# A change to a kernel

A Trainium2 kernel in raw Bass for eight cores. Each change is traced through the code before it is run; then its result is given, and at the end why.

## The inputs

From the reference program:

~~~python
kernel_name = 'mk_sandwich_d1_jaxref_1024_fff1e0'
def setup_inputs(seed: int = 0):
    np.random.seed(seed)
    _w = jnp.asarray
    def _L0_attn_setup():
        import jax, jax.numpy as jnp
        import numpy as np
        DIM_Q = 1024
        DIM_K = 1024
        DIM_V = 1024
        OUT_DIM = 1024
        B, N = (4, 2048)
        def _layer_norm(h, gamma, beta, eps=1e-05):
            mu = jnp.mean(h, axis=-1, keepdims=True)
            var = jnp.mean(jnp.square(h - mu), axis=-1, keepdims=True)
            return (h - mu) * jax.lax.rsqrt(var + eps) * gamma + beta
        key = jax.random.key(seed)
        ks = jax.random.split(key, 8)
        s_in = 1.0 / np.sqrt(DIM_Q)
        s_v = 1.0 / np.sqrt(DIM_V)
        return {'x': jax.random.normal(ks[0], (B, N, DIM_Q), dtype=jnp.float32), 'Wq': jax.random.normal(ks[1], (DIM_Q, DIM_K), dtype=jnp.float32) * s_in, 'Wk': jax.random.normal(ks[2], (DIM_Q, DIM_K), dtype=jnp.float32) * s_in, 'Wv': jax.random.normal(ks[3], (DIM_Q, DIM_V), dtype=jnp.float32) * s_in, 'Wfc': jax.random.normal(ks[4], (DIM_V, OUT_DIM), dtype=jnp.float32) * s_v, 'bfc': jax.random.normal(ks[5], (OUT_DIM,), dtype=jnp.float32) * 0.02, 'gamma': jnp.ones((DIM_V,), dtype=jnp.float32), 'beta': jnp.zeros((DIM_V,), dtype=jnp.float32)}
    _L0_attn_in = _L0_attn_setup()
    def _L0_ffn_setup():
        import jax, jax.numpy as jnp
        import numpy as np
        B, S, D = (8, 4096, 1024)
        E, R, K = (6, 16, 2)
        key = jax.random.key(seed)
        ks = jax.random.split(key, 9)
        sc = 0.02
        return {'x': jax.random.normal(ks[0], (B, S, D), jnp.float32), 'base_W': jax.random.normal(ks[1], (D, D), jnp.float32) * sc, 'base_b': jax.random.normal(ks[2], (D,), jnp.float32) * sc, 'shared_A': jax.random.normal(ks[3], (R, D), jnp.float32) * sc, 'shared_B': jax.random.normal(ks[4], (D, R), jnp.float32) * sc, 'routed_A': jax.random.normal(ks[5], (E, R, D), jnp.float32) * sc, 'routed_B': jax.random.normal(ks[6], (E, D, R), jnp.float32) * sc, 'router_W': jax.random.normal(ks[7], (E, D), jnp.float32) * sc, 'router_b': jax.random.normal(ks[8], (E,), jnp.float32) * sc}
    _L0_ffn_in = _L0_ffn_setup()
    _d = {
        "L0_attn_x": _L0_attn_in["x"],
        "L0_attn_Wq": _L0_attn_in["Wq"],
        "L0_attn_Wk": _L0_attn_in["Wk"],
        "L0_attn_Wv": _L0_attn_in["Wv"],
        "L0_attn_Wfc": _L0_attn_in["Wfc"],
        "L0_attn_bfc": _L0_attn_in["bfc"],
        "L0_attn_gamma": _L0_attn_in["gamma"],
        "L0_attn_beta": _L0_attn_in["beta"],
        "L0_ffn_base_W": _L0_ffn_in["base_W"],
        "L0_ffn_base_b": _L0_ffn_in["base_b"],
        "L0_ffn_shared_A": _L0_ffn_in["shared_A"],
        "L0_ffn_shared_B": _L0_ffn_in["shared_B"],
        "L0_ffn_routed_A": _L0_ffn_in["routed_A"],
        "L0_ffn_routed_B": _L0_ffn_in["routed_B"],
        "L0_ffn_router_W": _L0_ffn_in["router_W"],
        "L0_ffn_router_b": _L0_ffn_in["router_b"],
    }
    _x0 = _d["L0_attn_x"]
    _d["L0_attn_x"] = jax.random.normal(jax.random.fold_in(jax.random.key(seed), 1), (4, 8192, 1024), dtype=_x0.dtype)
    del _x0
    return _d
~~~

## The kernel

This version passes the check below. Parts that the changes do not touch are left out, as marked.

~~~python
import numpy as np
import concourse.bass as bass
import concourse.mybir as mybir
from concourse.bass_utils import run_bass_kernel_spmd
from contextlib import ExitStack
F32 = mybir.dt.float32
BF16 = mybir.dt.bfloat16
AF = mybir.ActivationFunctionType
ALU = mybir.AluOpType
AX = mybir.AxisListType
D = 1024
NCH = 8
SEQ = 8192
NBATCH = 4
NCORE = 8
GQ = 256
NG = 16
KT = 512
NKV = SEQ // KT
EPS = 1e-5
SCALE = 1.0 / 32.0
EXPB = -64.0
RING = 4
PTRING = 8
LAG = 2
XS = 3
XB = 3
NS = 118
NH = 113
ITEMS = []
for _c in range(NCH):
    ITEMS += [("wq", _c), ("wk", _c)]
ITEMS += [("x", t) for t in range(8)]
ITEMS += [("wv", c) for c in range(NCH)]
ITEMS += [("wf", c) for c in range(NCH)]
ITEMS += [("bw", c) for c in range(NCH)]
ITEMS += [("lb", 0)]
ITEMS += [("x", t) for t in range(8, 64)]
NTH = {it: n for n, it in enumerate(ITEMS)}
EPI = [["h0"], ["h1"], ["h2"], ["h3"], ["ss"], ["a0"], ["a1"], ["v0"], [],
       ["x0", "a2"], ["n0", "a3"], ["r0", "v1"], ["m0"], ["x1", "t0"],
       ["n1"], ["r1"], ["m1"], ["t1"], ["s"], ["gt"], [], ["w"], ["f0"],
       ["f1", "u0"], [], ["o0", "f2"], ["f3", "u1"], [], ["o1"]]
HELD = range(1, len(EPI) - EPI.index(["f0"]))
def kbs_of(g):
    kbs = list(range(g + 1))
    return kbs[::-1] if g % 2 == 1 else kbs
def diag(g, ms):
    return kbs_of(g)[ms // 4] == g
def half(g, ms):
    return diag(g, ms) and ms % 4 >= 2
def x_entries(tiles):
    n = len(tiles)
    out = []
    for k in range(n + 3):
        e = []
        for lag, st in ((3, "pt"), (2, "pb"), (1, "pr"), (0, "pa")):
            if 0 <= k - lag < n:
                e.append((st, 0, tiles[k - lag]))
        out.append(e)
    return out
def w_entries(items):
    n = len(items)
    out = []
    for k in range(n + 1):
        e = []
        if k >= 1:
            e.append(("wd", 0, items[k - 1]))
        if k < n:
            e.append(("ws", 0, items[k]))
        out.append(e)
    return out
def prep_of(g):
    nth = lambda k: [NTH[k, c] for c in range(NCH)]
    if g == 0:
        return (x_entries(list(range(4, 8))) + w_entries(nth("wv"))
                + w_entries(nth("wf")) + [[("cb", 0, 0)]])
    if g == 1:
        return (w_entries(nth("bw") + [NTH["lb", 0]])
                + x_entries(list(range(8, 12))))
    if g == 2:
        return x_entries(list(range(12, 20)))
    if g + 2 < NG:
        return x_entries(list(range(4 * g + 8, 4 * g + 12)))
    return []
def schedule():
    out = []
    for c in range(2 * NCH):
        out.append(("pc", 0, c))
    out.append(("A0", 0, 0))
    xe = x_entries(list(range(4)))
    for k in range(8):
        out.append(("A1", 0, k))
        if k < len(xe):
            out.extend(xe[k])
    out.append(("xh", 0, 0))
    for j in range(4):
        out.append(("q", 0, j))
    epi = []
    for g in range(NG):
        m_all = 4 * (g + 1)
        prep = prep_of(g)
        steps = list(range(0 if g == 0 else LAG, m_all))
        ne, npr = len(epi), len(prep)
        for n, ms in enumerate(steps):
            out.append(("S", g, ms))
            if ms >= 1 and diag(g, ms - 1):
                out.append(("mk", g, ms - 1))
            if ms >= LAG:
                out.append(("AV", g, ms - LAG))
            while epi and (ne - len(epi)) * len(steps) < ne * (n + 1):
                out.extend(epi.pop(0))
            held = epi and len(epi) in HELD
            while (prep and not held
                   and (npr - len(prep)) * len(steps) < npr * (n + 1)):
                out.extend(prep.pop(0))
        if diag(g, m_all - 1):
            out.append(("mk", g, m_all - 1))
        if g + 1 < NG:
            out.append(("xh", g + 1, 0))
            out.append(("q", g + 1, 0))
        out.append(("AV", g, m_all - 2))
        if g + 1 < NG:
            out.append(("q", g + 1, 1))
        out.append(("AV", g, m_all - 1))
        out.append(("rb", g, 0))
        out.append(("fin", g, 0))
        if g + 1 < NG:
            out.append(("q", g + 1, 2))
            out.append(("q", g + 1, 3))
            for ms in range(LAG):
                out.append(("S", g + 1, ms))
                if ms and diag(g + 1, ms - 1):
                    out.append(("mk", g + 1, ms - 1))
        epi = [[(s, g, 0) for s in turn] for turn in EPI]
    for turn in epi:
        out.extend(turn)
    return out
ORDER = schedule()
MBASE = [sum(4 * (k + 1) for k in range(g)) for g in range(NG)]
BANKS = ("S0", "S1", "O0", "O1", "O2", "O3", "E0", "E1")
A1_BANKS = ("S0", "S1", "O0", "O1", "O2", "O3", "S0", "S1")
ONE_E = ("q", "h0", "h1", "h2", "h3", "ss", "a0", "a1", "a2", "a3", "t0",
# ... lines 144 to 146 left out
    use, ebank, turn = {}, {}, 0
    for tag in ORDER:
        stage, g, ms = tag
# ... lines 150 to 159 left out
        elif stage in ONE_E:
# ... lines 161 to 169 left out
USE, EBANK = bank_uses()
def kv_loads():
    cache, used, count = {}, {}, [0] * RING
    loads, where = [], {}
    def slot(kb, future):
        for s, k in cache.items():
            if k == kb:
                return s
        if len(cache) < RING:
            s = len(cache)
        else:
            def nxt(k):
                return future.index(k) if k in future else 10 ** 9
            s = max(cache, key=lambda sl: nxt(cache[sl]))
        cache[s] = kb
        loads.append((kb, s, used.get(s, 0)))
        count[s] += 1
        return s
    for g in range(NG):
        kbs = kbs_of(g)
        slot_of = {kb: slot(kb, kbs) for kb in kbs[:RING - 1]}
        for ms in range(4 * (g + 1)):
            kbi, sbi = ms // 4, ms % 4
            if sbi == 0 and kbi + RING - 2 <= g:
                k2 = kbs[kbi + RING - 2]
                slot_of[k2] = slot(k2, kbs[max(0, kbi - 1):])
            s = slot_of[kbs[kbi]]
            where[g, ms] = (s, count[s])
            used[s] = MBASE[g] + ms + 1
    return loads, where
KV_LOADS, KV_AT = kv_loads()
MASKS = {}
for _tag in ORDER:
    if _tag[0] == "mk":
        MASKS[_tag[1], _tag[2]] = len(MASKS) + 1
def build():
    nc = bass.Bass("TRN2", target_bir_lowering=False,
# ... lines 207 to 209 left out
    def din(name, shape):
        dr[name] = nc.dram_tensor(name, shape, F32, kind="ExternalInput").ap()
# ... lines 212 to 223 left out
    out = nc.dram_tensor("out", [NG, 2, 128, D], F32,
                         kind="ExternalOutput").ap()
    kscr = nc.dram_tensor("kscr", [NKV, 128, NCH * KT], BF16,
                          kind="Internal").ap()
    vscr = nc.dram_tensor("vscr", [NKV, 128, 4 * D], BF16,
                          kind="Internal").ap()
    st = ExitStack()
    with st:
        def sb(name, shape, dt):
            return st.enter_context(nc.sbuf_tensor("s_" + name, shape, dt))
        def sem(name):
            return st.enter_context(nc.semaphore(name))
        psS = [st.enter_context(nc.psum_tensor(f"psS{b}", [128, 512], F32))
               for b in range(2)]
        psO = st.enter_context(nc.psum_tensor("psO", [128, 2048], F32))
        psE = st.enter_context(nc.psum_tensor("psE", [128, 1024], F32))
        wa = sb("wa", [128, NCH * D], BF16)
        wv = sb("wv", [128, NCH * D], BF16)
        wfc = sb("wfc", [128, NCH * D], BF16)
        bw = sb("bw", [128, NCH * D], BF16)
        ktile = sb("ktile", [128, RING * NCH * KT], BF16)
        vtile = sb("vtile", [128, RING * 4 * D], BF16)
        xh = sb("xh", [128, 2 * NCH * GQ], BF16)
        qp = sb("qp", [128, 2 * NCH * GQ], BF16)
        ptb = sb("ptb", [128, PTRING * GQ], BF16)
        acc = sb("acc", [128, 2 * GQ], F32)
        rinv = sb("rinv", [128, GQ], F32)
        tmp = sb("tmp", [128, 512], F32)
        xs = sb("xs", [128, XS * D], F32)
# ... lines 253 to 256 left out
        xk = sb("xk", [128, 2 * D], BF16)
        ks = sb("ks", [128, 2 * D], BF16)
# ... lines 259 to 262 left out
        lb = sb("lb", [128, D], BF16)
# ... lines 264 to 279 left out
        full = {b: sem(f"full_{b}") for b in BANKS}
        free = {b: sem(f"free_{b}") for b in BANKS}
        con = sem("consts")
        small_in = sem("small_in")
        bfc_in = sem("bfc_in")
# ... lines 285 to 291 left out
        prs_rdy = sem("prs_rdy")
        xk_rdy = sem("xk_rdy")
        ks_rdy = sem("ks_rdy")
        vst_out = [sem(f"vst_out{b}") for b in range(2)]
        kst_out = [sem(f"kst_out{b}") for b in range(2)]
        k_in = [sem(f"k_in{s}") for s in range(RING)]
        v_in = [sem(f"v_in{s}") for s in range(RING)]
        xh_in = [sem(f"xh_in{b}") for b in range(2)]
        xb_in = [sem(f"xb_in{b}") for b in range(XB)]
        mask_done = sem("mask_done")
        av_done = sem("av_done")
# ... lines 303 to 316 left out
        out_done = [sem(f"out_done{b}") for b in range(XB)]
        def bank_of(b):
            n = int(b[1])
            if b[0] == "S":
                return psS[n][:]
            return (psO if b[0] == "O" else psE)[:, n * 512:(n + 1) * 512]
        def pt_ap(m, lo=0):
            off = (m % PTRING) * GQ
            return ptb[:, off + lo:off + GQ]
        def xs_ap(n):
            return xs[:, (n % XS) * D:(n % XS + 1) * D]
        def xb_ap(g, qb):
            s = (2 * g + qb) % XB
            return xb[:, s * D:(s + 1) * D]
        def q_view(buf, g, c):
            o = (g % 2) * NCH * GQ
            return buf[:, o:o + NCH * GQ].rearrange(
                "p (s c q) -> p s c q", s=2, c=NCH)[:, :, c, :]
        def eb(tag):
            b = EBANK[tag]
            return psE[:, b * 512:(b + 1) * 512], f"E{b}"
        def after(tag, b):
            return USE[tag + (b,)] + 1
        with nc.Block() as block:
            @block.sync
            def _(e):
                seen = set()
                for kb, s, used in KV_LOADS:
                    if kb not in seen:
                        seen.add(kb)
                        for b in range(2):
                            e.wait_ge(kst_out[b], 16 * 2 * (kb + 1))
                            e.wait_ge(vst_out[b], 16 * 2 * (kb + 1))
                    if used:
                        e.wait_ge(av_done, used)
                    e.dma_start(
                        out=ktile[:, s * NCH * KT:(s + 1) * NCH * KT],
                        in_=kscr[kb]).then_inc(k_in[s], 16)
                    e.dma_start(
                        out=vtile[:, s * 4 * D:(s + 1) * 4 * D],
                        in_=vscr[kb]).then_inc(v_in[s], 16)
                for b in range(XB):
                    e.wait_ge(out_done[b], 16 * len(range(b, 2 * NG, XB)))
            @block.gpsimd
            def _(e):
                srcs = {"wq": "wqt", "wk": "wkt", "wv": "wv", "wf": "wfc",
                        "bw": "basewt", "x": "xkv"}
                def load(n):
                    if n >= len(ITEMS):
                        return
                    kind, c = ITEMS[n]
                    if n >= XS:
                        e.wait_ge(xs_free[n % XS], n // XS)
                    if kind == "lb":
                        e.dma_start(out=xs_ap(n)[0:NH, :],
                                    in_=dr["lb"]).then_inc(xs_in[n % XS], 16)
                    else:
                        e.dma_start(out=xs_ap(n),
                                    in_=dr[srcs[kind]][c]).then_inc(
                                        xs_in[n % XS], 16)
# ... lines 377 to 381 left out
                for o, i in ((wsm[:].rearrange("p (c o) -> p c o", o=NS),
# ... lines 383 to 387 left out
                             (rb12[:], dr["rb12"])):
                    e.dma_start(out=o, in_=i).then_inc(small_in, 16)
                for tag in ORDER:
                    stage, g, ms = tag
                    if stage in ("pc", "wd"):
                        load(ms + XS)
                    elif stage == "pb":
                        load(NTH["x", ms] + XS)
                        e.wait_ge(xk_rdy, ms + 1)
                        o = (ms % 2) * D
                        e.dma_start(
                            out=vscr[ms // 4][:, (ms % 4) * D:
                                              (ms % 4 + 1) * D],
                            in_=xk[:, o:o + D]).then_inc(vst_out[ms % 2],
                                                        16)
                    elif stage == "pt":
                        e.wait_ge(ks_rdy, ms + 1)
                        o = (ms % 2) * D
                        e.dma_start(
                            out=kscr[ms // 4][:, (ms % 4) * D:
                                              (ms % 4 + 1) * D],
                            in_=ks[:, o:o + D]).then_inc(kst_out[ms % 2],
                                                        16)
                    elif stage == "xh":
                        for b in range(2):
                            e.wait_ge(kst_out[b], 16 * 2 * (g + 1))
                        if g >= 2:
                            b = eb(("h3", g - 2, 0))[1]
                            e.wait_ge(full[b], after(("h3", g - 2, 0), b))
                        o = (g % 2) * NCH * GQ
                        e.dma_start(
                            out=xh[:, o:o + NCH * GQ].rearrange(
                                "p (s d) -> p s d", s=2),
                            in_=kscr[g].rearrange(
                                "p (s t d) -> p s t d", s=2, t=2)[:, :, 0, :],
                        ).then_inc(xh_in[g % 2], 16)
                    elif stage == "h0":
                        for qb in range(2):
                            n = 2 * g + qb
                            if n >= XB:
                                e.wait_ge(out_done[n % XB], 16 * (n // XB))
                            e.dma_start(out=xb_ap(g, qb),
                                        in_=dr["xq"][n]).then_inc(
# ... lines 431 to 437 left out
                for b in range(XB):
                    e.wait_ge(out_done[b], 16 * len(range(b, 2 * NG, XB)))
            @block.scalar
            def _(e):
                e.wait_ge(con, 1)
                for tag in ORDER:
# ... lines 444 to 486 left out
                    elif stage == "pr":
# ... lines 488 to 494 left out
                        if ms >= 2:
                            e.wait_ge(xk_rdy, ms - 1)
                        e.activation(out=sc_a[:, 2 + ms % 2:3 + ms % 2],
                                     in_=sc_a[:, 0:1], func=AF.Exp,
                                     scale=-0.5).then_inc(prs_rdy, 1)
                    elif stage == "pt":
                        bank, b = eb(tag)
                        e.wait_ge(full[b], after(tag, b))
                        if ms >= 2:
                            e.wait_ge(kst_out[ms % 2], 16 * (ms // 2))
                        o = (ms % 2) * D
                        e.activation(out=ks[:, o:o + D],
                                     in_=bank.bitcast(BF16),
                                     func=AF.Copy).then_inc(free[b], 1)
                        e.drain()
                        e.activation(out=sc_a[0:1, 30:31], in_=cst[0:1, 0:1],
                                     func=AF.Copy).then_inc(ks_rdy, 1)
                    elif stage == "q":
                        bank, b = eb(tag)
                        e.wait_ge(full[b], after(tag, b))
                        if g >= 2 and ms == 0:
                            e.wait_ge(av_done, MBASE[g - 1])
                        o = (g % 2) * NCH * GQ + ms * 512
                        e.activation(out=qp[:, o:o + 512], in_=bank,
# ... lines 519 to 634 left out
            def _(e):
# ... lines 636 to 640 left out
                e.memset(cbc[:], 0.0)
                e.drain()
                e.engine_nop().then_inc(con, 1)
                e.wait_ge(bfc_in, 16)
                e.wait_ge(small_in, 16 * 6)
                for tag in ORDER:
                    stage, g, ms = tag
                    if stage == "pc":
# ... lines 649 to 731 left out
                    elif stage == "pb":
                        n = NTH["x", ms]
                        o = (ms % 2) * 14
                        e.wait_ge(prs_rdy, ms + 1)
                        if ms >= 2:
                            e.wait_ge(vst_out[ms % 2], 16 * (ms // 2))
                            t2 = ("pt", 0, ms - 2)
                            b2 = eb(t2)[1]
                            e.wait_ge(full[b2], after(t2, b2))
                        e.tensor_scalar(
                            out=xk[:, (ms % 2) * D:(ms % 2 + 1) * D],
                            in0=xs_ap(n), scalar1=st_p[:, o + 12:o + 13],
                            scalar2=sc_a[:, 2 + ms % 2:3 + ms % 2],
                            op0=ALU.subtract, op1=ALU.mult).then_inc(
                                xs_free[n % XS], 1)
                        e.drain()
                        e.engine_nop().then_inc(xk_rdy, 1)
                    elif stage == "mk":
                        m = MBASE[g] + ms
                        b = f"S{m % 2}"
                        lo = 128 if ms % 4 >= 2 else 0
                        e.wait_ge(free[b], after(("S", g, ms), b))
                        pt = pt_ap(m)[:, lo:lo + 128]
                        e.tensor_mul(
                            out=pt, in0=pt,
                            in1=masks[:, (ms % 2) * 128:(ms % 2 + 1) * 128],
                        ).then_inc(mask_done, 1)
# ... lines 759 to 782 left out
                    elif stage == "fin":
                        e.drain()
                        e.wait_ge(av_done, MBASE[g] + 4 * (g + 1))
                        o = (g % 2) * NCH * GQ
                        y4 = xh[:, o:o + NCH * GQ].rearrange(
                            "p (s c q) -> p c s q", s=2, c=NCH)
                        for k in range(4):
                            if k:
                                e.drain()
                            e.tensor_mul(
# ... lines 793 to 795 left out
                                in1=rinv[:].unsqueeze(1).broadcast_to(
                                    [128, 2, GQ])).then_inc(free[f"O{k}"], 1)
                            e.drain()
                            y = y4[:, 2 * k:2 * k + 2]
# ... lines 800 to 804 left out
                    elif stage in ("a0", "a1", "a2", "a3"):
# ... lines 806 to 815 left out
                        e.scalar_tensor_tensor(
                            out=av[:, hh], in0=bank,
                            scalar=sc_a[:, 6 + qb:7 + qb], in1=cbc[:, hh],
                            op0=ALU.mult, op1=ALU.add).then_inc(free[b], 1)
                    elif stage in ("x0", "x1"):
                        qb = int(stage[1])
                        n = 2 * g + qb
                        e.wait_ge(ra_rdy, n + 1)
                        e.wait_ge(xb_in[n % XB], 16 * (n // XB + 1))
                        e.drain()
                        e.scalar_tensor_tensor(
                            out=xb_ap(g, qb), in0=av[:],
                            scalar=sc_a[:, 10 + qb:11 + qb], in1=xb_ap(g, qb),
                            op0=ALU.mult, op1=ALU.add).then_inc(x1_done, 1)
                    elif stage in ("n0", "n1"):
                        qb = int(stage[1])
# ... lines 832 to 920 left out
                    elif stage in ("o0", "o1"):
# ... lines 922 to 924 left out
                        for h in range(2):
# ... lines 926 to 928 left out
                            e.scalar_tensor_tensor(
                                out=x, in0=bank,
                                scalar=sc_a[:, 22 + qb:23 + qb], in1=x,
                                op0=ALU.mult, op1=ALU.add).then_inc(
                                    free[b], 1)
                            e.drain()
                            e.engine_nop().then_inc(out_rdy, 1)
            @block.tensor
            def _(e):
                def claim(tag, b):
                    if USE[tag + (b,)]:
                        e.wait_ge(free[b], USE[tag + (b,)])
                e.wait_ge(con, 1)
                e.wait_ge(small_in, 16 * 6)
                for tag in ORDER:
                    stage, g, ms = tag
                    if stage == "A0":
# ... lines 946 to 971 left out
                    elif stage == "cb":
                        e.wait_ge(wgt_rdy, 16)
                        for h in range(2):
                            b = f"E{h}"
                            claim(tag, b)
                            e.matmul(out=bank_of(b), lhsT=onesf[:],
                                     rhs=cbc[:, h * 512:(h + 1) * 512],
                                     start=True, stop=True).then_inc(
                                         full[b], 1)
                    elif stage == "pt":
                        bank, b = eb(tag)
                        e.wait_ge(xk_rdy, ms + 1)
                        claim(tag, b)
                        o = (ms % 2) * D
                        for c in range(NCH):
                            mm = e.transpose(
                                out=bank.bitcast(BF16)[
                                    :, c * 128:(c + 1) * 128],
                                in_=xk[:, o + c * 128:o + (c + 1) * 128],
                                identity=identb[:])
                        mm.then_inc(full[b], 1)
                    elif stage == "q":
                        bank, b = eb(tag)
                        if ms == 0:
                            e.wait_ge(xh_in[g % 2], 16 * (g // 2 + 1))
                            if g == 0:
                                for k in range(6, 8):
                                    b2 = A1_BANKS[k]
# ... lines 1000 to 1006 left out
                        for j in range(2):
                            for c in range(NCH):
                                o = c * D + (2 * ms + j) * 128
                                mm = e.matmul(
                                    out=bank[:, j * 256:(j + 1) * 256],
                                    lhsT=wa[:, o:o + 128],
                                    rhs=q_view(xh, g, c),
                                    start=c == 0, stop=c == NCH - 1)
                        mm.then_inc(full[b], 1)
                    elif stage == "S":
                        m = MBASE[g] + ms
                        b = f"S{m % 2}"
                        slot, nth = KV_AT[g, ms]
                        lo = 128 if half(g, ms) else 0
                        e.wait_ge(k_in[slot], 16 * nth)
                        if ms == 0:
                            for j in range(2, 4):
                                b2 = eb(("q", g, j))[1]
# ... lines 1025 to 1035 left out
                    elif stage == "AV":
                        m = MBASE[g] + ms
                        slot, nth = KV_AT[g, ms]
                        last = ms == 4 * (g + 1) - 1
                        lo = 128 if half(g, ms) else 0
                        e.wait_ge(v_in[slot], 16 * nth)
                        sb_ = f"S{m % 2}"
                        e.wait_ge(free[sb_], after(("S", g, ms), sb_))
                        if diag(g, ms):
# ... lines 1045 to 1056 left out
                    elif stage == "rb":
                        bank, b = eb(tag)
                        e.wait_ge(acc_done, MBASE[g] + 4 * (g + 1))
                        claim(tag, b)
                        e.matmul(out=bank[:, 0:256], lhsT=onesf[:],
                                 rhs=acc[:, (g % 2) * GQ:(g % 2 + 1) * GQ],
                                 start=True, stop=True).then_inc(full[b], 1)
                    elif stage in ("h0", "h1", "h2", "h3"):
                        i = int(stage[1])
# ... lines 1066 to 1070 left out
                        for j in range(2):
                            for c in range(NCH):
                                o = c * D + (2 * i + j) * 128
                                mm = e.matmul(
                                    out=bank[:, j * 256:(j + 1) * 256],
                                    lhsT=wv[:, o:o + 128],
                                    rhs=q_view(xh, g, c),
                                    start=c == 0, stop=c == NCH - 1)
                        mm.then_inc(full[b], 1)
                    elif stage == "ss":
# ... lines 1081 to 1147 left out
                    elif stage in ("f0", "f1", "f2", "f3"):
# ... lines 1149 to 1165 left out
                        e.matmul(out=bank,
                                 lhsT=whT[0:NH, qb * 128:(qb + 1) * 128],
                                 rhs=lb[0:NH, hh], start=False,
                                 stop=True).then_inc(full[b], 1)
    return nc
WN = {}
# ... lines 1172 to 1174 left out
def _layouts(inputs, core):
# ... lines 1176 to 1186 left out
        np.full((128, 128), float(p), dtype=np.float32)], axis=1)
# ... lines 1188 to 1191 left out
    return {
# ... lines 1193 to 1208 left out
        "rb12": f32(np.tile(f32(inputs["L0_ffn_router_b"]).reshape(1, 6),
# ... lines 1210 to 1213 left out
def kernel(**inputs):
    nc = build()
    in_maps = [_layouts(inputs, c) for c in range(NCORE)]
    res = run_bass_kernel_spmd(nc, in_maps, core_ids=list(range(NCORE)))
    outp = np.empty((NBATCH, SEQ // 128, 128, D), dtype=np.float32)
    for c in range(NCORE):
        b, p = c // 2, c % 2
        o = np.asarray(res.results[c]["out"]).reshape(NG * 2, 128, D)
        for g in range(NG):
            for u in range(2):
                outp[b, 4 * g + 2 * u + p] = o[2 * g + u]
    return outp.reshape(NBATCH, SEQ, D)
~~~

## The check

Each version is built for the chip and then run in the instruction-level simulator with its race detector on. The run must end, and the outputs must be finite and agree with the reference within bounds. A version can fail by a data race, a semaphore race, a deadlock, NaN or inf, wrong values, a read of memory that it has not written, or a refusal by the build. The simulator fills memory that was never written with NaN and refuses most reads of bytes that still belong to an earlier tile. The race detector takes semaphore waits and drains, with what follows from them, as order. Queue order serves between TensorE's matmuls and transposes, except in the row-tile case below; on another engine it does not order a compute instruction's write after an earlier compute instruction's read, whatever the distance. It also counts as data races, when nothing orders them, two engines on one PSUM bank and 32-partition quadrant, reads included; two matmuls from different row tiles of one tiling mode into one bank and quadrant; and two Pool instructions in which different Q7 cores both read or both write the same 16 partitions, the cores being counted from each operand's start partition. A wait on an engine's compute instruction covers its earlier compute instructions. Most reads of SBUF or PSUM bytes last written under another tensor's name are refused, padding included.

## Change 1, to the kernel above

~~~diff
--- before.py
+++ after.py
@@ -24,24 +24,26 @@
 PTRING = 8
 LAG = 2
 XS = 3
-XB = 3
+XB = 2
+YR = 3
+NDIR = 4
 NS = 118
 NH = 113
 ITEMS = []
 for _c in range(NCH):
     ITEMS += [("wq", _c), ("wk", _c)]
-ITEMS += [("x", t) for t in range(8)]
+ITEMS += [("x", t) for t in range(12)]
 ITEMS += [("wv", c) for c in range(NCH)]
 ITEMS += [("wf", c) for c in range(NCH)]
+ITEMS += [("x", t) for t in range(12, 16)]
 ITEMS += [("bw", c) for c in range(NCH)]
 ITEMS += [("lb", 0)]
-ITEMS += [("x", t) for t in range(8, 64)]
+ITEMS += [("x", t) for t in range(16, 64)]
 NTH = {it: n for n, it in enumerate(ITEMS)}
 EPI = [["h0"], ["h1"], ["h2"], ["h3"], ["ss"], ["a0"], ["a1"], ["v0"], [],
        ["x0", "a2"], ["n0", "a3"], ["r0", "v1"], ["m0"], ["x1", "t0"],
        ["n1"], ["r1"], ["m1"], ["t1"], ["s"], ["gt"], [], ["w"], ["f0"],
        ["f1", "u0"], [], ["o0", "f2"], ["f3", "u1"], [], ["o1"]]
-HELD = range(1, len(EPI) - EPI.index(["f0"]))
 def kbs_of(g):
     kbs = list(range(g + 1))
     return kbs[::-1] if g % 2 == 1 else kbs
@@ -72,17 +74,26 @@
     return out
 def prep_of(g):
     nth = lambda k: [NTH[k, c] for c in range(NCH)]
+    sb = lambda *k: x_entries([4 * i + j for i in k for j in range(4)])
     if g == 0:
-        return (x_entries(list(range(4, 8))) + w_entries(nth("wv"))
-                + w_entries(nth("wf")) + [[("cb", 0, 0)]])
+        return sb(1)
     if g == 1:
-        return (w_entries(nth("bw") + [NTH["lb", 0]])
-                + x_entries(list(range(8, 12))))
+        return sb(2) + w_entries(nth("wv"))
     if g == 2:
-        return x_entries(list(range(12, 20)))
+        return w_entries(nth("wf")) + sb(3)
+    if g == 3:
+        return w_entries(nth("bw") + [NTH["lb", 0]]) + sb(4)
+    if g == 4:
+        return sb(5, 6)
     if g + 2 < NG:
-        return x_entries(list(range(4 * g + 8, 4 * g + 12)))
+        return sb(g + 2)
     return []
+def turns_of(g, queued, steps):
+    if g < 2:
+        return 0
+    if g == 2:
+        return 5
+    return min(queued, max(len(EPI), steps))
 def schedule():
     out = []
     for c in range(2 * NCH):
@@ -97,27 +108,52 @@
     for j in range(4):
         out.append(("q", 0, j))
     epi = []
+    held = False
+    later = []
+    def rows():
+        while later and ("pt", 0, 4 * later[0] + 3) in out:
+            out.append(("xh", later.pop(0), 0))
+    def turn():
+        nonlocal held
+        for stage, g, _ in epi.pop(0):
+            if stage == "a0" and g == 0:
+                out.append(("cb", 0, 0))
+            out.append((stage, g, 0))
+            if stage == "h3" and g + YR < NG:
+                later.append(g + YR)
+            if stage == "f0":
+                held = True
+            if stage == "o1":
+                held = False
     for g in range(NG):
         m_all = 4 * (g + 1)
         prep = prep_of(g)
         steps = list(range(0 if g == 0 else LAG, m_all))
-        ne, npr = len(epi), len(prep)
+        npr, ne = len(prep), turns_of(g, len(epi), len(steps))
+        done = 0
         for n, ms in enumerate(steps):
             out.append(("S", g, ms))
             if ms >= 1 and diag(g, ms - 1):
                 out.append(("mk", g, ms - 1))
             if ms >= LAG:
                 out.append(("AV", g, ms - LAG))
-            while epi and (ne - len(epi)) * len(steps) < ne * (n + 1):
-                out.extend(epi.pop(0))
-            held = epi and len(epi) in HELD
+            while done * len(steps) < ne * (n + 1):
+                turn()
+                done += 1
             while (prep and not held
                    and (npr - len(prep)) * len(steps) < npr * (n + 1)):
                 out.extend(prep.pop(0))
+            rows()
+        while held:
+            turn()
+        while prep:
+            out.extend(prep.pop(0))
+        rows()
+        if g < 2:
+            out.append(("xh", g + 1, 0))
         if diag(g, m_all - 1):
             out.append(("mk", g, m_all - 1))
         if g + 1 < NG:
-            out.append(("xh", g + 1, 0))
             out.append(("q", g + 1, 0))
         out.append(("AV", g, m_all - 2))
         if g + 1 < NG:
@@ -132,9 +168,9 @@
                 out.append(("S", g + 1, ms))
                 if ms and diag(g + 1, ms - 1):
                     out.append(("mk", g + 1, ms - 1))
-        epi = [[(s, g, 0) for s in turn] for turn in EPI]
-    for turn in epi:
-        out.extend(turn)
+        epi += [[(s, g, 0) for s in turn_] for turn_ in EPI]
+    while epi:
+        turn()
     return out
 ORDER = schedule()
 MBASE = [sum(4 * (k + 1) for k in range(g)) for g in range(NG)]
@@ -182,7 +218,10 @@
                 return future.index(k) if k in future else 10 ** 9
             s = max(cache, key=lambda sl: nxt(cache[sl]))
         cache[s] = kb
-        loads.append((kb, s, used.get(s, 0)))
+        if count[s]:
+            loads.append((kb, s, used[s]))
+        else:
+            assert kb == s < NDIR
         count[s] += 1
         return s
     for g in range(NG):
@@ -198,6 +237,16 @@
             used[s] = MBASE[g] + ms + 1
     return loads, where
 KV_LOADS, KV_AT = kv_loads()
+def kv_places():
+    av_at = {MBASE[g] + ms + 1: n for n, (st, g, ms) in enumerate(ORDER)
+             if st == "AV"}
+    pt_at = {ms: n for n, (st, g, ms) in enumerate(ORDER) if st == "pt"}
+    at, last = {}, 0
+    for kb, s, used in KV_LOADS:
+        last = max(last, av_at[used], pt_at[4 * kb + 3])
+        at.setdefault(last, []).append((kb, s, used))
+    return at
+KV_PLACES = kv_places()
 MASKS = {}
 for _tag in ORDER:
     if _tag[0] == "mk":
@@ -243,7 +292,7 @@
         bw = sb("bw", [128, NCH * D], BF16)
         ktile = sb("ktile", [128, RING * NCH * KT], BF16)
         vtile = sb("vtile", [128, RING * 4 * D], BF16)
-        xh = sb("xh", [128, 2 * NCH * GQ], BF16)
+        xh = sb("xh", [128, YR * NCH * GQ], BF16)
         qp = sb("qp", [128, 2 * NCH * GQ], BF16)
         ptb = sb("ptb", [128, PTRING * GQ], BF16)
         acc = sb("acc", [128, 2 * GQ], F32)
@@ -294,9 +343,10 @@
         ks_rdy = sem("ks_rdy")
         vst_out = [sem(f"vst_out{b}") for b in range(2)]
         kst_out = [sem(f"kst_out{b}") for b in range(2)]
+        dir_out = [sem(f"dir_out{b}") for b in range(NDIR)]
         k_in = [sem(f"k_in{s}") for s in range(RING)]
         v_in = [sem(f"v_in{s}") for s in range(RING)]
-        xh_in = [sem(f"xh_in{b}") for b in range(2)]
+        xh_in = [sem(f"xh_in{b}") for b in range(YR)]
         xb_in = [sem(f"xb_in{b}") for b in range(XB)]
         mask_done = sem("mask_done")
         av_done = sem("av_done")
@@ -328,9 +378,16 @@
         def xb_ap(g, qb):
             s = (2 * g + qb) % XB
             return xb[:, s * D:(s + 1) * D]
-        def q_view(buf, g, c):
-            o = (g % 2) * NCH * GQ
-            return buf[:, o:o + NCH * GQ].rearrange(
+        def xh_tile(t):
+            if t // 4 < NDIR:
+                return vtile[:, t * D:(t + 1) * D]
+            return xk[:, (t % 2) * D:(t % 2 + 1) * D]
+        def q_view(g, c, direct=False):
+            if direct:
+                return ktile[:, g * NCH * KT:(g + 1) * NCH * KT].rearrange(
+                    "p (s t c q) -> p s t c q", s=2, t=2, c=NCH)[:, :, 0, c, :]
+            o = (g % YR) * NCH * GQ
+            return xh[:, o:o + NCH * GQ].rearrange(
                 "p (s c q) -> p s c q", s=2, c=NCH)[:, :, c, :]
         def eb(tag):
             b = EBANK[tag]
@@ -341,22 +398,53 @@
             @block.sync
             def _(e):
                 seen = set()
-                for kb, s, used in KV_LOADS:
-                    if kb not in seen:
-                        seen.add(kb)
-                        for b in range(2):
-                            e.wait_ge(kst_out[b], 16 * 2 * (kb + 1))
-                            e.wait_ge(vst_out[b], 16 * 2 * (kb + 1))
-                    if used:
+                for n, (stage, g, ms) in enumerate(ORDER):
+                    sbk = ms // 4
+                    cols = slice((ms % 4) * D, (ms % 4 + 1) * D)
+                    ring = slice((ms % 2) * D, (ms % 2 + 1) * D)
+                    if stage == "pb" and sbk >= NDIR:
+                        e.wait_ge(xk_rdy, ms + 1)
+                        e.dma_start(out=vscr[sbk][:, cols],
+                                    in_=xk[:, ring]).then_inc(
+                                        vst_out[ms % 2], 16)
+                    elif stage == "pt" and sbk >= NDIR:
+                        e.wait_ge(ks_rdy, ms + 1)
+                        e.dma_start(out=kscr[sbk][:, cols],
+                                    in_=ks[:, ring]).then_inc(
+                                        kst_out[ms % 2], 16)
+                    elif stage == "pt" and ms % 4 == 3:
+                        e.wait_ge(xk_rdy, ms + 1)
+                        e.dma_start(
+                            out=vscr[sbk],
+                            in_=vtile[:, sbk * 4 * D:(sbk + 1) * 4 * D],
+                        ).then_inc(dir_out[sbk], 16)
+                        e.wait_ge(ks_rdy, ms + 1)
+                        e.dma_start(
+                            out=kscr[sbk],
+                            in_=ktile[:, sbk * NCH * KT:(sbk + 1) * NCH * KT],
+                        ).then_inc(dir_out[sbk], 16)
+                    for kb, s, used in KV_PLACES.get(n, ()):
+                        if kb not in seen:
+                            seen.add(kb)
+                            if kb < NDIR:
+                                e.wait_ge(dir_out[kb], 32)
+                            else:
+                                nst = 16 * 2 * (kb + 1 - NDIR)
+                                for b in range(2):
+                                    e.wait_ge(kst_out[b], nst)
+                                    e.wait_ge(vst_out[b], nst)
+                        if s not in seen:
+                            e.wait_ge(dir_out[s], 32)
                         e.wait_ge(av_done, used)
-                    e.dma_start(
-                        out=ktile[:, s * NCH * KT:(s + 1) * NCH * KT],
-                        in_=kscr[kb]).then_inc(k_in[s], 16)
-                    e.dma_start(
-                        out=vtile[:, s * 4 * D:(s + 1) * 4 * D],
-                        in_=vscr[kb]).then_inc(v_in[s], 16)
-                for b in range(XB):
-                    e.wait_ge(out_done[b], 16 * len(range(b, 2 * NG, XB)))
+                        e.dma_start(
+                            out=ktile[:, s * NCH * KT:(s + 1) * NCH * KT],
+                            in_=kscr[kb]).then_inc(k_in[s], 16)
+                        e.dma_start(
+                            out=vtile[:, s * 4 * D:(s + 1) * 4 * D],
+                            in_=vscr[kb]).then_inc(v_in[s], 16)
+                for b in range(2):
+                    e.wait_ge(kst_out[b], 16 * 2 * (NKV - NDIR))
+                    e.wait_ge(vst_out[b], 16 * 2 * (NKV - NDIR))
             @block.gpsimd
             def _(e):
                 srcs = {"wq": "wqt", "wk": "wkt", "wv": "wv", "wf": "wfc",
@@ -393,34 +481,25 @@
                         load(ms + XS)
                     elif stage == "pb":
                         load(NTH["x", ms] + XS)
-                        e.wait_ge(xk_rdy, ms + 1)
-                        o = (ms % 2) * D
-                        e.dma_start(
-                            out=vscr[ms // 4][:, (ms % 4) * D:
-                                              (ms % 4 + 1) * D],
-                            in_=xk[:, o:o + D]).then_inc(vst_out[ms % 2],
-                                                        16)
-                    elif stage == "pt":
-                        e.wait_ge(ks_rdy, ms + 1)
-                        o = (ms % 2) * D
-                        e.dma_start(
-                            out=kscr[ms // 4][:, (ms % 4) * D:
-                                              (ms % 4 + 1) * D],
-                            in_=ks[:, o:o + D]).then_inc(kst_out[ms % 2],
-                                                        16)
                     elif stage == "xh":
-                        for b in range(2):
-                            e.wait_ge(kst_out[b], 16 * 2 * (g + 1))
-                        if g >= 2:
-                            b = eb(("h3", g - 2, 0))[1]
-                            e.wait_ge(full[b], after(("h3", g - 2, 0), b))
-                        o = (g % 2) * NCH * GQ
+                        if g >= YR:
+                            b = eb(("h3", g - YR, 0))[1]
+                            e.wait_ge(full[b], after(("h3", g - YR, 0), b))
+                        o = (g % YR) * NCH * GQ
+                        if g < NDIR:
+                            e.wait_ge(ks_rdy, 4 * g + 3)
+                            src = ktile[:, g * NCH * KT:(g + 1) * NCH * KT]
+                        else:
+                            for b in range(2):
+                                e.wait_ge(kst_out[b],
+                                          16 * 2 * (g + 1 - NDIR))
+                            src = kscr[g]
                         e.dma_start(
                             out=xh[:, o:o + NCH * GQ].rearrange(
                                 "p (s d) -> p s d", s=2),
-                            in_=kscr[g].rearrange(
+                            in_=src.rearrange(
                                 "p (s t d) -> p s t d", s=2, t=2)[:, :, 0, :],
-                        ).then_inc(xh_in[g % 2], 16)
+                        ).then_inc(xh_in[g % YR], 16)
                     elif stage == "h0":
                         for qb in range(2):
                             n = 2 * g + qb
@@ -500,10 +579,14 @@
                     elif stage == "pt":
                         bank, b = eb(tag)
                         e.wait_ge(full[b], after(tag, b))
-                        if ms >= 2:
-                            e.wait_ge(kst_out[ms % 2], 16 * (ms // 2))
-                        o = (ms % 2) * D
-                        e.activation(out=ks[:, o:o + D],
+                        if ms // 4 < NDIR:
+                            dst = ktile[:, ms * D:(ms + 1) * D]
+                        else:
+                            if ms >= 4 * NDIR + 2:
+                                e.wait_ge(kst_out[ms % 2],
+                                          16 * ((ms - 4 * NDIR) // 2))
+                            dst = ks[:, (ms % 2) * D:(ms % 2 + 1) * D]
+                        e.activation(out=dst,
                                      in_=bank.bitcast(BF16),
                                      func=AF.Copy).then_inc(free[b], 1)
                         e.drain()
@@ -641,8 +724,6 @@
                 e.memset(cbc[:], 0.0)
                 e.drain()
                 e.engine_nop().then_inc(con, 1)
-                e.wait_ge(bfc_in, 16)
-                e.wait_ge(small_in, 16 * 6)
                 for tag in ORDER:
                     stage, g, ms = tag
                     if stage == "pc":
@@ -733,13 +814,14 @@
                         n = NTH["x", ms]
                         o = (ms % 2) * 14
                         e.wait_ge(prs_rdy, ms + 1)
-                        if ms >= 2:
-                            e.wait_ge(vst_out[ms % 2], 16 * (ms // 2))
+                        if ms >= 4 * NDIR + 2:
+                            e.wait_ge(vst_out[ms % 2],
+                                      16 * ((ms - 4 * NDIR) // 2))
                             t2 = ("pt", 0, ms - 2)
                             b2 = eb(t2)[1]
                             e.wait_ge(full[b2], after(t2, b2))
                         e.tensor_scalar(
-                            out=xk[:, (ms % 2) * D:(ms % 2 + 1) * D],
+                            out=xh_tile(ms),
                             in0=xs_ap(n), scalar1=st_p[:, o + 12:o + 13],
                             scalar2=sc_a[:, 2 + ms % 2:3 + ms % 2],
                             op0=ALU.subtract, op1=ALU.mult).then_inc(
@@ -750,6 +832,9 @@
                         m = MBASE[g] + ms
                         b = f"S{m % 2}"
                         lo = 128 if ms % 4 >= 2 else 0
+                        if m == 0:
+                            e.wait_ge(small_in, 16 * 6)
+                            e.wait_ge(bfc_in, 16)
                         e.wait_ge(free[b], after(("S", g, ms), b))
                         pt = pt_ap(m)[:, lo:lo + 128]
                         e.tensor_mul(
@@ -783,7 +868,8 @@
                     elif stage == "fin":
                         e.drain()
                         e.wait_ge(av_done, MBASE[g] + 4 * (g + 1))
-                        o = (g % 2) * NCH * GQ
+                        e.wait_ge(xh_in[g % YR], 16 * (g // YR + 1))
+                        o = (g % YR) * NCH * GQ
                         y4 = xh[:, o:o + NCH * GQ].rearrange(
                             "p (s c q) -> p c s q", s=2, c=NCH)
                         for k in range(4):
@@ -939,7 +1025,6 @@
                     if USE[tag + (b,)]:
                         e.wait_ge(free[b], USE[tag + (b,)])
                 e.wait_ge(con, 1)
-                e.wait_ge(small_in, 16 * 6)
                 for tag in ORDER:
                     stage, g, ms = tag
                     if stage == "A0":
@@ -980,20 +1065,25 @@
                                          full[b], 1)
                     elif stage == "pt":
                         bank, b = eb(tag)
+                        if ms == 0:
+                            e.wait_ge(small_in, 16 * 6)
                         e.wait_ge(xk_rdy, ms + 1)
                         claim(tag, b)
-                        o = (ms % 2) * D
+                        x = xh_tile(ms)
                         for c in range(NCH):
                             mm = e.transpose(
                                 out=bank.bitcast(BF16)[
                                     :, c * 128:(c + 1) * 128],
-                                in_=xk[:, o + c * 128:o + (c + 1) * 128],
+                                in_=x[:, c * 128:(c + 1) * 128],
                                 identity=identb[:])
                         mm.then_inc(full[b], 1)
                     elif stage == "q":
                         bank, b = eb(tag)
                         if ms == 0:
-                            e.wait_ge(xh_in[g % 2], 16 * (g // 2 + 1))
+                            if g < NDIR:
+                                e.wait_ge(ks_rdy, 4 * g + 3)
+                            else:
+                                e.wait_ge(xh_in[g % YR], 16 * (g // YR + 1))
                             if g == 0:
                                 for k in range(6, 8):
                                     b2 = A1_BANKS[k]
@@ -1010,7 +1100,7 @@
                                 mm = e.matmul(
                                     out=bank[:, j * 256:(j + 1) * 256],
                                     lhsT=wa[:, o:o + 128],
-                                    rhs=q_view(xh, g, c),
+                                    rhs=q_view(g, c, g < NDIR),
                                     start=c == 0, stop=c == NCH - 1)
                         mm.then_inc(full[b], 1)
                     elif stage == "S":
@@ -1018,7 +1108,10 @@
                         b = f"S{m % 2}"
                         slot, nth = KV_AT[g, ms]
                         lo = 128 if half(g, ms) else 0
-                        e.wait_ge(k_in[slot], 16 * nth)
+                        if nth == 1:
+                            e.wait_ge(ks_rdy, 4 * slot + ms % 4 + 1)
+                        else:
+                            e.wait_ge(k_in[slot], 16 * (nth - 1))
                         if ms == 0:
                             for j in range(2, 4):
                                 b2 = eb(("q", g, j))[1]
@@ -1038,7 +1131,10 @@
                         slot, nth = KV_AT[g, ms]
                         last = ms == 4 * (g + 1) - 1
                         lo = 128 if half(g, ms) else 0
-                        e.wait_ge(v_in[slot], 16 * nth)
+                        if nth == 1:
+                            e.wait_ge(xk_rdy, 4 * slot + ms % 4 + 1)
+                        else:
+                            e.wait_ge(v_in[slot], 16 * (nth - 1))
                         sb_ = f"S{m % 2}"
                         e.wait_ge(free[sb_], after(("S", g, ms), sb_))
                         if diag(g, ms):
@@ -1074,7 +1170,7 @@
                                 mm = e.matmul(
                                     out=bank[:, j * 256:(j + 1) * 256],
                                     lhsT=wv[:, o:o + 128],
-                                    rhs=q_view(xh, g, c),
+                                    rhs=q_view(g, c),
                                     start=c == 0, stop=c == NCH - 1)
                         mm.then_inc(full[b], 1)
                     elif stage == "ss":
~~~

### Trace

1. The diff in order.
- Constants: XB 3→2, YR=3, NDIR=4; ITEMS reordered; HELD removed.
- prep_of and turns_of: preparation and epilogue turns paced anew, epilogues queued.
- schedule: `rows`, `turn`, `held`; "xh" and "cb" move.
- kv_loads: the first fill of each slot is no longer a load; KV_PLACES is new.
- xh grows to three slots; `dir_out` is new; xh_in has three.
- xh_tile and q_view address vtile, ktile and xh.
- sync: takes the stores and places the loads by ORDER.
- gpsimd: "xh" reads ktile for g<4.
- scalar "pt" and vector "pb": write ktile and vtile for tiles below 16.
- vector: small_in and bfc_in move to the first "mk"; "fin" waits on xh_in.
- tensor: small_in moves to "pt" 0; q, S and AV waits change.

2. Space. xh gains 8·256·2 = 4096 bytes per partition. xb holds the fp32 xq tiles and loses 1024·4 = 4096. The net is zero. Semaphores change by +4 +1 −2 = +3.

3. Does ITEMS match the processing order? Processing gives wq/wk, x0–3, x4–7, x8–11, wv (g=1), wf, x12–15 (g=2), bw, lb, x16–19 (g=3), x20–27 (g=4). ITEMS lists exactly that. `load(n+XS)` waits on the xs_free that item n gives at the same stage, so the prefetch does not cross over.

4. Are weights ready for the queued epilogues? Period 2 runs five turns, h0 to ss of group 0; wv ended in period 1. a0(0) opens period 3, with "cb" just before it, and wf ended in period 2, so `wgt_rdy` 16 is reachable. For f0(0): period 3 has 14 steps, 29 turns and 17 prep entries. f0 is the 18th turn, reached at n=8 (17·14 = 238 < 261). At n=7 prep has popped while popped·14 < 136, giving ten entries, which are all of w_entries(bw+lb). The last "wd" therefore precedes f0, and `held` does not block it.

5. Is each xh(g) placed before its users? xh(0) precedes q(0), and xh(1), xh(2) end periods 0 and 1. xh(3) follows h3(0) and pt 15, both in period 2. Period 3's remaining 24 turns of group 0 plus five reach h3(1), and pt 19 is in its prep, so xh(4) precedes q(4). Period g≥3 runs at least 29 turns, reaching h3(g−2); period 14 reaches h3(12), giving xh(15). The final `while held` keeps q, rb and fin out of the f/o span.

6. First contents of ktile and vtile. Slots fill kb 0→0, 1→1, 2→2, 3→3 at g=0..3, so the assert holds. Scalar writes ktile at `ms*D`; slot kb begins at kb·4096, and tile 4kb+j lands at j·1024, matching kscr. ks_rdy rises after a drain. S waits `ks_rdy >= 4*slot + ms%4 + 1`, AV the same on xk_rdy. For later contents `16*(nth-1)` counts only real loads.

7. q for g<4 reads tiles 4g and 4g+2 through `"p (s t c q)"` (2·2·8·128 = 4096). `ks_rdy >= 4g+3` covers both. gpsimd's xh DMA takes the same half under the same wait.

8. Can a reload overwrite a slot while xh or a store still reads it? The first reload is kb 4 into slot 0 in g=4, used = MBASE[4]+4. Sync waits `dir_out[s]` 32, which is both stores. The xh DMA finishes before `fin` passes `xh_in`; fin(3) frees O banks that AV(4,·) must reuse, and AV(4,3) precedes the reload. The claim line in AV is left out, but the bank protocol of `free[O]` needs it. Slot 1 is next (g=5, used MBASE[4]+8), later still. `seen` mixes kb and s: a value below four in it means dir_out of that number was already waited for, so the mix is harmless.

9. Does sync deadlock? Every load is placed at the cumulative maximum of its AV and its pt. For g=4 the AV is (4,3), beside S(4,5), while the first use is S(4,16). For g=5, kb 5 evicts kb 1 with used MBASE[4]+8; pt 23 is in period 4; S(5,0) follows. For g=7, kb 7 evicts kb 3, used MBASE[6]+16 of 28. Each place precedes the first S, and a stalled sync depends only on earlier ORDER positions.

10. Semaphore counts on the stores. For tiles ≥16, scalar waits `16*((ms-16)//2)`: tile 18 waits 16, tile 22 waits 48. One store per parity is in flight. The sync load of kb 5 waits 64 = four stores. The end waits 16·2·12 = 384 against 24 tiles per parity. dir_out has two transfers, but is only waited at the full 32.

11. Does dropping the vst/pt waits for ms<18 expose a buffer? Tiles 0–15 each have their own vtile range, and xk is first written by 16 and 17. Tile 18 waits vst_out[0] 16 and the transpose of 16. st_p is safe because pa(k) follows pb(k−2), which waited prs_rdy.

12. xh slot reuse. xh(g) waits for the full count of h3(g−3), the last printed matmul reading that slot. xh_in[0] cannot reach 32 before fin(0) passed 16, since h3(0) follows fin(0). Fin writes in place after av_done, and its new xh_in wait orders it behind the DMA that q no longer orders for g<4.

13. XB=2: h0(g) waits out_done[0] at 16·g, i.e. o0(g−1), and epilogues are queued in order, so that output precedes it. xb_in counts use XB throughout in the printed lines.

14. Constants. Vector's masks, router bias and bfc all come after mk(0,0), the first mk; pb uses only xs, st_p, sc_a. The transpose identity is waited for at pt 0. Left-out lines for pc, A0 and A1 might use a small input, but nothing printed does. Scalar waits only `con`, as before, and `cst` fits the memsets behind it.

15. Epilogues now straddle fin(g+1). Whether a left-out stage keeps a single buffer across that boundary cannot be seen. Printed shared ones include xh (three slots), and av and xb (serial by epilogue).

16. Weighing: no printed line gives a fault. The riskiest new access is the reload of ktile slots beside the xh DMA, closed by `e.wait_ge(xh_in[g % YR], ...)` in fin followed by the O-bank handover and `e.wait_ge(av_done, used)`. The forecast is a pass, with the residue in left-out lines.

Verdict before the run: it passes the check (chance of passing: 80 in 100).

### Result

The version passed the check. It also gave the right result on a Trainium2 chip.

## Why change 1 passed

A near version deadlocked:

~~~text
DeadlockException: Deadlock detected!
simulate(): machine quiescent with 5 timeline(s) still parked — deadlock:
  Core 0: DVE waits for PL, PL waits for ACT, ACT waits for DVE.
  Core 0: DVE is stuck at I-5722 (EventSemaphore, just before kernel.py:801): xs_in2 (Sem121) is 240 and must be >= 256. PL I-679 (DMACopy, kernel.py:456) would add 16, but comes 3 instructions after I-676, where PL is stuck; 19 more instructions would add to it.
[cut]
~~~

From that version to this one:

~~~diff
--- before.py
+++ after.py
@@ -110,4 +110,8 @@
     epi = []
     held = False
+    later = []
+    def rows():
+        while later and ("pt", 0, 4 * later[0] + 3) in out:
+            out.append(("xh", later.pop(0), 0))
     def turn():
         nonlocal held
@@ -116,6 +120,6 @@
                 out.append(("cb", 0, 0))
             out.append((stage, g, 0))
-            if stage == "h3" and g + 3 < NG:
-                out.append(("xh", g + 3, 0))
+            if stage == "h3" and g + YR < NG:
+                later.append(g + YR)
             if stage == "f0":
                 held = True
@@ -140,8 +144,10 @@
                    and (npr - len(prep)) * len(steps) < npr * (n + 1)):
                 out.extend(prep.pop(0))
+            rows()
         while held:
             turn()
         while prep:
             out.extend(prep.pop(0))
+        rows()
         if g < 2:
             out.append(("xh", g + 1, 0))
~~~

The place where it could most easily have broken is the Pool queue, which issues both the `xh` copies and every `load`. At `xh` for g=3 Pool stops on `e.wait_ge(ks_rdy, 4 * g + 3)`, 15, which scalar reaches at `pt` of tile 14. The passing order emits that row only once `("pt", 0, 4 * later[0] + 3) in out`, so the loads its tiles need are already queued ahead of it.

The near version appended `xh` 3 right after `h3` of group 0. In period 2 that is at `n` 6, the seventh step, when 10 of 16 preparation entries are out; the next two, with `pb` 12, follow. `pb` 12 issues `load(NTH["x", ms] + XS)`, item 44+3 = 47, tile 15, the 16th load into slot 2: `xs_in2` 256, the value in the message. The spacing fits: I-676 the `ks_rdy` wait, then the copy, the `xs_free` wait and I-679 the load (roles likely). Vector cannot pass `pa` 15, so `pb` 14 and `pt` 14 never run, and scalar, likely at `pr` 15, waits for vector.

The rule comes from the code and the message: Pool must not wait for work whose input it loads later.

The trace in hindsight. The forecast was right. Step 5 decided it: "xh(3) follows h3(0) and pt 15" is the ordering that `rows` enforces. It was used only to place `xh` before its users; the deadlock question in step 9 covered sync alone, so the Pool cycle was never followed. Recounting the schedule, loads, semaphore values and turns finds two false details, and neither carries the verdict. Step 5 has period 14 reach `h3` of group 12, but the queued turns run out in period 12, so that `h3` and `xh` 15 already come in period 13, still before `q` of group 15. Step 15 says that epilogues straddle `fin(g+1)`. Periods 0 and 1 run no turns, so the epilogues of groups 0 to 7 begin after `fin(g+1)` and straddle `fin(g+2)`; only those of groups 9 and 10 straddle `fin(g+1)`. Step 2 took the `xb` dtype, step 8 the claim before `AV` and step 11 the `pa` body from left-out lines; steps 14 and 15 left doubts there. The pass settles for the simulator that those lines raise no detected fault. The chip run gave the right result separately.

To carry over. When a schedule moves a waiting copy on a queue that also issues loads, check that every load needed to raise the awaited semaphore stands earlier on that same queue.
